# A change to a kernel

A Trainium2 kernel in raw Bass. Each change is traced through the code before it is run; then its result is given, and at the end why.

## The inputs

The reference program's inputs, by name, type and shape:

~~~text
x: float32 [8, 512, 2048]
ctx_4096: float32 [8, 512, 2048]
L0_ffn_W: float32 [2048, 2048]
L0_ffn_bias: float32 [2048]
L0_ffn_A: float32 [16, 16, 2048]
L0_ffn_Bf: float32 [16, 2048, 16]
L0_ffn_coeffs: float32 [16]
L0_ffn_scales: float32 [16]
~~~

## The kernel

This version passes the check below. Parts that the changes do not touch are left out, as marked.

~~~python
from contextlib import ExitStack
import numpy as np
import concourse.bass as bass
from concourse import mybir
F32 = mybir.dt.float32
F16 = mybir.dt.float16
I32 = mybir.dt.int32
ALU = mybir.AluOpType
ACT = mybir.ActivationFunctionType
AX = mybir.AxisListType
T = 128
BATCH, L, D = 8, 512, 2048
TB = L // T
WC = 512
CH = 256
CHUNKS = D // CH
N = BATCH * CHUNKS
SUB = CH // T
XB, VB, LB = 3, 2, 5
LAG, KQ, WR = 14, 4, 3
PW, PREPARED = 4, 8
TOPK = int(2 * np.log(L))
KEPT2 = TOPK - 8
NEG = -3.0e38
EPS = 1e-5
ROWS = BATCH * L
TILES = ROWS // T
OT = D // T
DB = D // T
EXPERTS, RANK = 16, 16
# ... lines 31 to 36 stand in the diff
LINKS, TILE_LINKS = 12, 9
def position_order():
    p = np.arange(T)
    return np.concatenate([p, 2 * T - 1 - p, 2 * T + p, L - 1 - p])
def transform_matrices():
    half = 2 * T
    at, lag = np.arange(T) + 0.5, np.arange(half)
    even, odd = np.arange(0, T, 2), np.arange(1, T, 2)
    cyc = 2 * np.pi * np.concatenate([even, odd]) / half
    neg = 2 * np.pi * (np.arange(T) + 0.5) / half
    nyquist = np.sin(np.pi * at)
# ... lines 48 to 64 stand in the diff
        return
    engine.wait_ge(sem, value)
def wait_apart(nc, engine, sem, value, cell):
    at_least(engine, sem, value)
    nc.vector.memset(cell, 0.0)
def inverse_root(nc, dve, veps, root, sq, out, gain, link, base):
    nc.vector.tensor_scalar(root.bitcast(I32), veps.bitcast(I32), -0.5, float(ROOT_BITS), ALU.mult, ALU.add
                            ).then_inc(link, 1)
    for i in range(3):
        last = i == 2
        at = base + 4 * i
        dve.wait_ge(link, at + 1)
        nc.vector.tensor_tensor(sq, root, root, ALU.mult).then_inc(link, 1)
        dve.wait_ge(link, at + 2)
        nc.vector.tensor_tensor(sq, sq, veps, ALU.mult).then_inc(link, 1)
        dve.wait_ge(link, at + 3)
        factor = gain if last else 1.0
        nc.vector.tensor_scalar(sq, sq, -0.5 * factor, 1.5 * factor, ALU.mult, ALU.add).then_inc(link, 1)
        dve.wait_ge(link, at + 4)
        op = nc.vector.tensor_tensor(out if last else root, root, sq, ALU.mult)
        if last:
            return op
        op.then_inc(link, 1)
def inverse_root_of_tile(nc, dve, veps, root, sq, out, gain, link, base):
    nc.vector.tensor_scalar(root.bitcast(I32), veps.bitcast(I32), -0.5, float(ROOT_BITS), ALU.mult, ALU.add
                            ).then_inc(link, 1)
    for i in range(3):
        last = i == 2
        factor = gain if last else 1.0
        at = base + 3 * i
        dve.wait_ge(link, at + 1)
        nc.vector.tensor_scalar(sq, root, root, veps, ALU.mult, ALU.mult).then_inc(link, 1)
        dve.wait_ge(link, at + 2)
        nc.vector.tensor_scalar(sq, sq, -0.5 * factor, 1.5 * factor, ALU.mult, ALU.add).then_inc(link, 1)
        dve.wait_ge(link, at + 3)
        op = nc.vector.tensor_scalar(out if last else root, sq, root, None, ALU.mult)
        if last:
            return op
        op.then_inc(link, 1)
class Shared:
    def __init__(self, nc, ctx, x, values, consts):
        sb = lambda name, shape, dt=F32: ctx.enter_context(nc.sbuf_tensor(name, shape, dt))
        sem = lambda name: ctx.enter_context(nc.semaphore(name))
# ... lines 108 to 118 stand in the diff
        self.ident_in = sem("ident_in")
        self.const_in = [sem(f"const_in{i}") for i in range(2)]
        self.x_in = [sem(f"x_in{i}") for i in range(XB)]
        self.v_in = [sem(f"v_in{i}") for i in range(VB)]
        self.last_in = [sem(f"last_in{i}") for i in range(LB)]
    def load_x(self, sp, n):
        sp.dma_start(self.xs[n % XB][:, :, :], chunk_of(self.x, n)).then_inc(self.x_in[n % XB], 16)
    def load_v(self, sp, n):
        sp.dma_start(self.vs[n % VB][:, :, :], chunk_of(self.values, n)).then_inc(self.v_in[n % VB], 16)
        sp.dma_start(self.last[n % LB][:, :], last_row_of(self.values, n).partition_broadcast(T)
                     ).then_inc(self.last_in[n % LB], 16)
# ... lines 130 to 136 stand in the diff
def chunk_of(dram, n):
    return dram[n // CHUNKS, :, columns_of(n)].rearrange("(k p) d -> p k d", p=T)
def parts_of(dram, n):
    return dram[n // CHUNKS, :, :, columns_of(n)].rearrange("k p d -> p k d")
def last_row_of(dram, n):
# ... lines 142 to 149 stand in the diff
    with ExitStack() as ctx:
        sb = lambda name, shape, dt=F32: ctx.enter_context(nc.sbuf_tensor(name, shape, dt))
        sem = lambda name: ctx.enter_context(nc.semaphore(name))
# ... lines 153 to 161 left out
        with ExitStack() as early:
            pre = lambda name, shape, dt=F32: early.enter_context(nc.sbuf_tensor(name, shape, dt))
# ... lines 164 to 166 left out
            p_hi = [pre(f"p_hi{i}", [T, D], F16) for i in range(2)]
            p_lo = [pre(f"p_lo{i}", [T, D], F16) for i in range(2)]
            p_hi_t = [pre(f"p_hi_t{i}", [T, DB, T], F16) for i in range(2)]
            p_lo_t = pre("p_lo_t", [T, DB, T], F16)
        b_in_sb = w_sb[:, 2:4, :].rearrange("p a d -> p (a d)").rearrange("p (e i r) -> p e i r", e=EXPERTS, i=OT)
        attn = sb("f_attn", [T, D])
        row_hi = sb("f_rowhi", [T, D], F16)
        row_lo = sb("f_rowlo", [T, D], F16)
        w_hi = [sb(f"f_whi{i}", [T, TB, KQ, T], F16) for i in range(WR)]
        w_lo = [sb(f"f_wlo{i}", [T, TB, KQ, T], F16) for i in range(WR)]
        h_hi = [sb(f"f_hhi{i}", [T, KQ, L], F16) for i in range(4)]
        h_lo = [sb(f"f_hlo{i}", [T, KQ, L], F16) for i in range(4)]
# ... lines 179 to 192 left out
        tq = sb("a_tq", [T, TB, CH])
        tv = sb("a_tv", [T, TB, CH])
        vk = [sb(f"a_vk{i}", [T, 5, CH]) for i in range(2)]
        uk = [sb(f"a_uk{i}", [T, 5, CH]) for i in range(2)]
        prod = sb("a_prod", [T, 4, CH])
        zu = sb("a_zu", [T, 4, CH])
        zv = sb("a_zv", [T, 4, CH])
        zf = sb("a_zf", [T, 4, CH])
        tu = sb("a_tu", [T, 4, CH])
        tw = sb("a_tw", [T, 4, CH])
        tf = sb("a_tf", [T, 4, CH])
# ... lines 204 to 220 stand in the diff
        corr = ps[:, 0:2, :, :].rearrange("p g j c -> p g (j c)")
        mask_set = sem("a_mask_set")
        q_normed = sem("a_q_normed")
# ... lines 224 to 247 left out
        top_b_found = sem("a_top_b_found")
        top_b_cut = sem("a_top_b_cut")
        all_marked = sem("a_all_marked")
# ... lines 251 to 259 stand in the diff
        w0_used = sem("a_w0_used")
        z_paired = sem("a_z_paired")
        z_added = sem("a_z_added")
# ... lines 263 to 265 left out
        last_raised = sem("a_last_raised")
# ... lines 267 to 344 left out
        def finished_group(w):
            at = product_window(w - 1)
            return 4 * at[0] + at[1] // 2 if at and at[1] % 2 else None
        @block.sync
        def _(sp):
            def load_x(n):
                if n < N:
                    at_least(sp, q_mm, 2 * (n - XB + 1))
                    shared.load_x(sp, n)
            def load_v(n):
                if n >= N:
                    return
                at_least(sp, v_mm, 2 * (n - VB + 1))
                at_least(sp, z_added, n - LB + 1)
                shared.load_v(sp, n)
# ... lines 360 to 368 left out
            def load_attn(r, early):
# ... lines 370 to 374 left out
                cols = slice(0, D) if r % TB else slice(0, D - CH) if early else slice(D - CH, D)
                sp.wait_ge(parts_out, 16 * (CHUNKS * (r // TB + 1) - (r % TB == 0 and early)))
                sp.dma_start(attn[:, cols], part_rows[r * T:(r + 1) * T, cols]).then_inc(attn_in, 16)
# ... lines 378 to 383 stand in the diff
            def store_h(r):
                sp.wait_ge(hi_done, r + 1)
                sp.dma_start(hrow[0, r * T:(r + 1) * T, :], row_hi[:, :]).then_inc(h_out, 16)
# ... lines 387 to 396 left out
            def load_weights(u):
# ... lines 398 to 401 left out
                for dst, source in ((w_hi, whi), (w_lo, wlo)):
                    sp.dma_start(dst[u % WR][:, :, :, :].rearrange("p a k o -> p (a k o)"),
                                 source[:, o, q].rearrange("p a k o -> p (a k o)")).then_inc(w_in[u % WR], 16)
            def load_h(b, q):
                if b >= BATCH:
                    return
                unit_read(16 * (b - 1) + 12 + q)
                sp.wait_ge(h_out, 32 * TB * (b + 1))
                cols = slice(q * KQ * T, (q + 1) * KQ * T)
                for dst, part in ((h_hi, 0), (h_lo, 1)):
                    sp.dma_start_transpose(dst[q][:, :, :], hrow[part, b * L:(b + 1) * L, cols]).then_inc(h_in[q], 16)
            def load_group(g):
# ... lines 414 to 422 left out
                sp.dma_start(x1p[:, :, :], x1s[b * L:(b + 1) * L, cols].rearrange("(i p) d -> p i d", p=T)
# ... lines 424 to 456 left out
            def load_first_rows(k, dst):
                sp.dma_start(dst, x_rows[k * T:(k + 1) * T, :]).then_inc(px_in[k], 16)
            shared.load_v(sp, 0)
            shared.load_fold(sp)
            load_first_rows(0, rows[0][:, :])
            load_first_rows(1, rows[1][:, :])
            load_first_rows(2, w_sb[:, 0, :])
# ... lines 464 to 470 stand in the diff
            per = EXPERTS // ER
            for h in range(ER):
                for vec, dst in ((coeffs, mix), (scales, mix2)):
                    part = vec[h * per:(h + 1) * per].unsqueeze(1).broadcast_to([per, RANK])
                    sp.dma_start(dst[:, h:h + 1], part.unsqueeze(2)).then_inc(mix_in, 16)
# ... lines 476 to 483 left out
            for w in range(windows + 1):
                r, g, at = row_tile(w), finished_group(w), product_window(w)
# ... lines 486 to 494 left out
                if at:
# ... lines 496 to 501 left out
                    store_group(g)
                    load_group(g + 1)
                if row_tile(w - 1) is not None:
# ... lines 505 to 510 stand in the diff
                    load_tile(2 * w - 4 + PW)
                    turn_high(2 * w - 3)
                    store_low(2 * w - 4)
# ... lines 514 to 520 left out
                if at:
                    load_weights(unit + 3)
                load_v(w + 3)
                if w == LAG - 1:
# ... lines 525 to 532 stand in the diff
                    load_tile(2 * w - 3 + PW)
                    store_low(2 * w - 3)
                if PREPARED + 1 <= w < PREPARED + 1 + TB:
                    for n in range(TB * (w - PREPARED - 1), TB * (w - PREPARED)):
                        sp.dma_start(wscale[n * T:(n + 1) * T].unsqueeze(1), down[:, n:n + 1]).then_inc(scale_out, 16)
                if 1 <= w <= N:
# ... lines 539 to 541 left out
                if at and at[1] == 7:
                    load_h(at[0] + 1, 3)
            sp.wait_ge(out_out, 16 * 4 * BATCH)
        @block.tensor
        def _(pe):
            def fold_matmul(pair, j, k, source):
                return nc.tensor.matmul(ps[:, pair, j, :], fold[:, k, :], source, start=True, stop=True)
# ... lines 549 to 563 left out
            def queries(n):
# ... lines 565 to 569 left out
                    pe.wait_ge(out_moved, n - 1)
                fold_matmul(2, 0, 0, q[:, 0, :])
                fold_matmul(2, 1, 2, q[:, 3, :]).then_inc(q_mm, 1)
                if n < 2:
# ... lines 574 to 602 stand in the diff
                    pe.wait_ge(q_used, 2 * (n + 2))
                else:
                    pe.wait_ge(out_moved, n)
                lags(2, 0, w0_mm)
            def correlate(n):
                pe.wait_ge(prod_added, 2 * (n + 1))
                at_least(pe, w1_used, 2 * n)
                for g in range(SUB):
                    for cls in range(2):
                        for k in range(2):
                            mm = nc.tensor.matmul(corr[:, g, cls * 2 * T:(cls + 1) * 2 * T],
                                                  prod[:, 2 * k + cls, g * T:(g + 1) * T],
                                                  inv[:, cls, k, :], start=(k == 0), stop=(k == 1))
                    mm.then_inc(corr_mm, 1)
            def output(n):
                if n + 2 < N:
# ... lines 619 to 623 left out
                for j, z in enumerate((zu, zf)):
                    for i, (k0, s0, k1, s1) in enumerate(((0, 0, 3, 3), (2, 1, 1, 2))):
                        nc.tensor.matmul(ps[:, 2 + j, i, :], outm[:, k0, :], z[:, s0, :], start=True, stop=False)
                        mm = nc.tensor.matmul(ps[:, 2 + j, i, :], outm[:, k1, :], z[:, s1, :], start=False, stop=True)
                    mm.then_inc(out_mm, 1)
            def product(at, i):
                if at is None:
                    return
                b, part = at
                o, k = part // 2, 8 * (part % 2) + i
# ... lines 634 to 639 left out
                for t in range(TB):
# ... lines 641 to 647 left out
                    mm = nc.tensor.matmul(f_ps[:, t, :], h_lo[q][:, kq, rows_t], w_hi[u % WR][:, :, kq, :],
                                          start=False, stop=(k == DB - 1))
                    if k == DB - 1:
                        mm.then_inc(product_mm, 1)
                if kq == KQ - 1 and k < DB - 1:
                    mm.then_inc(w_read, 1)
            def turn_b(h):
                at_least(pe, b_weighted, h)
                turned_b = f_ps[:, :, :].rearrange("p a (i o) -> p (a i) o", o=T)
                for i in range(OT):
# ... lines 658 to 664 stand in the diff
                for h in range(ER):
                    mm = nc.tensor.matmul(f_ps[:, j, :], bt_sb[:, h, n * T:(n + 1) * T],
                                          a_sb[:, h, j * WC:(j + 1) * WC], start=(h == 0), stop=(h == ER - 1))
                mm.then_inc(delta_mm, 1)
            def fill(w, at, i):
                if i < 3 and 1 <= w <= PREPARED:
                    delta(2 * w - 2, i + 1)
                if 3 <= i < 7 and 1 <= w <= PREPARED:
                    delta(2 * w - 1, i - 3)
                if i == 7 and w < PREPARED:
                    delta(2 * w, 0)
                product(at, i)
            pe.wait_ge(shared.const_in[0], 16)
# ... lines 678 to 711 stand in the diff
                    queries(w + 1)
                if w == 0:
                    pe.wait_ge(b_weighted, ER)
                    pe.wait_ge(a_in, 16)
                    fill(w, at, 7)
        @block.scalar
        def _(act):
            def copy(out, source, **how):
                return nc.scalar.activation(out, source, ACT.Copy, **how)
            def normalise(n):
                if n >= N:
                    return
                act.wait_ge(shared.x_in[n % XB], 16 * (n // XB + 1))
                at_least(act, stat_done, TB * (n // CHUNKS))
                gain = stat[:, n // CHUNKS % 2]
                for k in range(TB):
                    op = nc.scalar.activation(xs[n % XB][:, k, :], xs[n % XB][:, k, :], ACT.Identity,
                                              bias=gain[:, 1, k:k + 1], scale=gain[:, 0, k:k + 1])
                op.then_inc(q_normed, 1)
            def double_last(n):
                if n >= N:
                    return
                act.wait_ge(shared.last_in[n % LB], 16 * (n // LB + 1))
# ... lines 735 to 741 stand in the diff
                    return
                k = m % (2 * TB)
                row = rows[w % 2]
                act.wait_ge(rows_in[w % 2], 16 * rows_job(w))
                copy(row[:, :], row[:, :], accum_out=row_sums[:, k:k + 1]).then_inc(rows_summed, 1)
                act.wait_ge(rows_summed, m + 1)
                copy(minus_mean[:, k:k + 1], row_sums[:, k:k + 1], scale=-1.0 / D).then_inc(mean_known, 1)
# ... lines 749 to 751 left out
            def move_spectrum(n, dst, mm, moved, patched):
                act.wait_ge(mm, 2 * n + 1)
                copy(dst[:, 1:3, :], ps[:, 2, :, :])
                copy(dst[:, 0, :], ps[:, 2, 0, :]).then_inc(moved, 1)
                act.wait_ge(mm, 2 * n + 2)
                copy(dst[:, 3, :], ps[:, 3, 0, :], scale=rows_but_0[:, 0:1])
                copy(dst[:, 4, :], ps[:, 3, 1, :])
                act.wait_ge(moved, n + 1)
                copy(dst[0:1, 1, :], ps[0:1, 3, 0, :]).then_inc(patched, 1)
            def move_values(n):
                at_least(act, w0_used, 2 * (n - 1))
# ... lines 763 to 773 stand in the diff
                    act.wait_ge(corr_mm, SUB * n + g + 1)
# ... lines 775 to 788 stand in the diff
                act.wait_ge(corr_folded, min(n + 2, N))
                copy(skew[:, :, :], ps[:, 2:4, 1, :]).then_inc(out_copied, 1)
            def row_normalise(w, r):
                act.wait_ge(f_shift_done, r + 1)
                act.wait_ge(x1_out, 16 * (r + 1))
                nc.scalar.activation(rows[w % 2][:, :], rows[w % 2][:, :], ACT.Identity, bias=f_shift[:, 0:1],
                                     scale=f_gain[:, 0:1]).then_inc(h_done, 1)
            def row_high(w, r):
                act.wait_ge(h_done, r + 1)
                at_least(act, h_out, 32 * r)
                copy(row_hi[:, :], rows[w % 2][:, :]).then_inc(hi_done, 1)
# ... lines 800 to 806 left out
            def tile_scaled(n):
                q = n % PW
                act.wait_ge(pw_scale_known, n + 1)
                copy(w_sb[:, q, :], w_sb[:, q, :], scale=up[n % 2][:, 0:1]).then_inc(pw_scaled, 1)
            def tile_high(n):
# ... lines 812 to 814 left out
                copy(p_hi[n % 2][:, :], w_sb[:, n % PW, :]).then_inc(p_hi_done, 1)
# ... lines 816 to 824 left out
            for k, packed in enumerate(b_sb):
                h, i = k // 2, k % 2 * 8
                copy(packed.rearrange("p a (i e r) -> p (a i) e r", e=EXPERTS // ER, r=RANK),
                     b_in_sb[:, h * EXPERTS // ER:(h + 1) * EXPERTS // ER, i:i + 8, :].rearrange("p e i r -> p i e r")
# ... lines 829 to 836 stand in the diff
                    tile_scaled(2 * w - 3)
                    tile_high(2 * w - 3)
                if w < N:
# ... lines 840 to 842 left out
                if w < N:
                    exponents(w)
                if w + 1 < N:
                    move_values(w + 1)
# ... lines 847 to 856 stand in the diff
                    row_normalise(w, r)
                    row_high(w, r)
                if 0 < w <= PREPARED:
# ... lines 860 to 862 left out
        def _(pool):
            def pairs(t):
                return t.rearrange("p (a j) c -> p j a c", j=2)
            def add(whole, part, op):
                return nc.gpsimd.tensor_tensor(whole, whole, part, op)
            def fold_values(n):
                if n >= N:
                    return
                v = vs[n % VB]
                pool.wait_ge(shared.v_in[n % VB], 16 * (n // VB + 1))
                at_least(pool, u_mm, 2 * n)
                by_half = pairs(v[:, :, :])
                nc.gpsimd.tensor_tensor(tv[:, 0:2, :], by_half[:, 0], by_half[:, 1], ALU.add).then_inc(v_paired, 1)
                pool.wait_ge(v_paired, n + 1)
                pool.wait_ge(doubled, n + 1)
                add(tv[:, 0:2, :], twice[:, :].unsqueeze(1).broadcast_to([T, 2, CH]), ALU.subtract
                    ).then_inc(v_lowered, 1)
                pool.wait_ge(v_lowered, n + 1)
                nc.gpsimd.tensor_tensor(tv[:, 2:4, :], by_half[:, 0], by_half[:, 1], ALU.subtract
# ... lines 882 to 884 left out
                nc.gpsimd.tensor_tensor(v[:, 0:2, :], by_half[:, 0], by_half[:, 1], ALU.add)
                nc.gpsimd.tensor_tensor(v[:, 2:4, :], by_half[:, 0], by_half[:, 1], ALU.subtract
                                        ).then_inc(v_folded, 1)
            def fold_queries(n):
                if n >= N:
# ... lines 890 to 893 left out
                nc.gpsimd.tensor_tensor(tq[:, 0:2, :], q[:, 0:2, :], q[:, 2:4, :], ALU.add)
                nc.gpsimd.tensor_tensor(tq[:, 2:4, :], q[:, 0:2, :], q[:, 2:4, :], ALU.subtract
# ... lines 896 to 898 left out
                nc.gpsimd.tensor_tensor(q[:, 0:2, :], by_half[:, 0], by_half[:, 1], ALU.add)
                nc.gpsimd.tensor_tensor(q[:, 2:4, :], by_half[:, 0], by_half[:, 1], ALU.subtract
                                        ).then_inc(q_folded, 1)
            def add_products(n):
                pool.wait_ge(q_used, 2 * (n + 1))
                add(prod[:, 0:2, :], term[:, 0:2, :], ALU.add).then_inc(prod_added, 1)
                add(prod[:, 2:4, :], term[:, 2:4, :], ALU.subtract).then_inc(prod_added, 1)
            def add_upper(n):
                pool.wait_ge(w1_used, 2 * (n + 1))
                add(zu[:, 0:2, :], tu[:, 0:2, :], ALU.add).then_inc(zu_added, 1)
                add(zu[:, 2:4, :], tu[:, 2:4, :], ALU.subtract)
                pool.wait_ge(zu_added, n + 1)
                pool.wait_ge(last_raised, n + 1)
                add(zu[0:1, 0, :], last[n % LB][0:1, :], ALU.add).then_inc(zu_raised, 1)
            def add_lower(n):
                pool.wait_ge(w0_used, 2 * (n + 1))
                add(zv[:, 0:2, :], tw[:, 0:2, :], ALU.add)
                add(zv[:, 2:4, :], tw[:, 2:4, :], ALU.subtract).then_inc(z_paired, 1)
                add(zf[:, 0:2, :], tf[:, 0:2, :], ALU.add).then_inc(zf_added, 1)
                add(zf[:, 2:4, :], tf[:, 2:4, :], ALU.subtract)
                pool.wait_ge(zf_added, n + 1)
                add(zf[0:1, 0, :], last[n % LB][0:1, :], ALU.add)
                pool.wait_ge(z_paired, n + 1)
                pool.wait_ge(zu_raised, n + 1)
                add(zu[:, 0:2, :], zv[:, 0:2, :], ALU.add)
                add(zu[:, 2:4, :], zv[:, 2:4, :], ALU.add).then_inc(z_added, 1)
            def add_row(w, r):
                pool.wait_ge(rows_in[w % 2], 16 * rows_job(w))
                pool.wait_ge(attn_in, 16 * (r + r // TB + 2))
                add(rows[w % 2][:, :], attn[:, :], ALU.add).then_inc(row_added, 1)
            def add_bias(g):
                pool.wait_ge(x1p_in, 16 * (g + 1))
                pool.wait_ge(bias_in, 16 * (g + 1))
                add(x1p[:, :, :], bias_sb[:, :].unsqueeze(1).broadcast_to([T, TB, WC]), ALU.add
                    ).then_inc(bias_added, 1)
            def add_group(g):
                pool.wait_ge(bias_added, g + 1)
                for t in range(TB):
                    pool.wait_ge(y_done, TB * g + t + 1)
                    add(x1p[:, t, :], y[:, t, :], ALU.add).then_inc(y_added, 1)
# ... lines 939 to 941 left out
            def tile_low(n):
                pool.wait_ge(p_hi_done, n + 1)
                at_least(pool, p_lo_turned, 16 * (n - 1))
                nc.gpsimd.tensor_tensor(p_lo[n % 2][:, :], w_sb[:, n % PW, :], p_hi[n % 2][:, :], ALU.subtract
# ... lines 946 to 951 left out
            for w in range(windows + 1):
                r, g, at = row_tile(w), finished_group(w), product_window(w)
                if 0 < w < N:
# ... lines 955 to 957 left out
                if 1 <= w <= N:
# ... lines 959 to 961 left out
                if 1 <= w <= N:
# ... lines 963 to 969 left out
                if at and at[1] % 2 == 0:
                    add_bias(4 * at[0] + at[1] // 2)
        @block.vector
        def _(dve):
            def product(out, a, b):
                return nc.vector.tensor_tensor(out, a, b, ALU.mult)
            def multiply_queries(n):
                v = vk[n % 2]
                dve.wait_ge(v_patched, n + 1)
                at_least(dve, corr_mm, SUB * n)
                at_least(dve, z_added, n - 1)
                dve.wait_ge(q_mm, 2 * n + 1)
                product(prod[:, 0:2, :], ps[:, 2, :, :], v[:, 0:3:2, :])
                product(term[:, 2:4, :], ps[:, 2, :, :], v[:, 3:5, :]).then_inc(q_used, 1)
# ... lines 984 to 995 stand in the diff
                dve.wait_ge(w1_mm, 2 * n + 1)
                dve.wait_ge(u_patched, n + 1)
                product(zu[:, 0:2, :], ps[:, 0, :, :], u[:, 0:3:2, :])
                product(zu[:, 2:4, :], ps[:, 0, :, :], u[:, 3:5, :]).then_inc(w1_used, 1)
                dve.wait_ge(w1_mm, 2 * n + 2)
                product(tu[:, 0:2, :], ps[:, 1, :, :], u[:, 3:5, :])
                product(tu[:, 2:4, :], ps[:, 1, :, :], u[:, 1:3, :]).then_inc(w1_used, 1)
            def multiply_lower(n):
                u, v = uk[n % 2], vk[n % 2]
                at_least(dve, z_added, n)
                dve.wait_ge(w0_mm, 2 * n + 1)
                product(zv[:, 0:2, :], ps[:, 2, :, :], v[:, 0:3:2, :])
                product(zv[:, 2:4, :], ps[:, 2, :, :], v[:, 3:5, :])
                product(zf[:, 0:2, :], ps[:, 2, :, :], u[:, 0:3:2, :])
                product(zf[:, 2:4, :], ps[:, 2, :, :], u[:, 3:5, :]).then_inc(w0_used, 1)
                dve.wait_ge(w0_mm, 2 * n + 2)
                dve.wait_ge(prod_added, 2 * min(n + 2, N))
                product(tw[:, 0:2, :], ps[:, 3, :, :], v[:, 3:5, :])
                product(tw[:, 2:4, :], ps[:, 3, :, :], v[:, 1:3, :])
                product(tf[:, 0:2, :], ps[:, 3, :, :], u[:, 3:5, :])
                product(tf[:, 2:4, :], ps[:, 3, :, :], u[:, 1:3, :]).then_inc(w0_used, 1)
            def part_corr(n):
                dve.wait_ge(odd_moved, SUB * (n + 1))
                even, odd = corr[:, :, 0:2 * T], corr[:, :, 2 * T:4 * T]
                nc.vector.tensor_tensor(odd, even, side[:, :, :], ALU.subtract)
                nc.vector.tensor_tensor(even, even, side[:, :, :], ALU.add).then_inc(corr_folded, 1)
            def largest(n):
                wait_apart(nc, dve, corr_folded, n + 1, idle[:, 0:1])
                for g in range(SUB):
                    op = nc.vector.max(top_a[:, g, :], corr[:, g, :])
                op.then_inc(top_a_found, 1)
                dve.wait_ge(top_a_found, n + 1)
                for g in range(SUB):
                    op = nc.vector.tensor_scalar(minus_max[:, g:g + 1], top_a[:, g, 0:1], -1.0, None, ALU.mult)
                op.then_inc(max_negated, 1)
            def choose(n):
                for g in range(SUB):
                    wait_apart(nc, dve, exp_done, SUB * n + g + 1, idle[:, 1 + g:2 + g])
                    nc.vector.match_replace(corr[:, g, :], top_a[:, g, :], corr[:, g, :], NEG).then_inc(first_marked, 1)
                for g in range(SUB):
                    wait_apart(nc, dve, first_marked, SUB * n + g + 1, idle[:, 3 + g:4 + g])
                    nc.vector.max(top_b[:, g, :], corr[:, g, :]).then_inc(top_b_found, 1)
                dve.wait_ge(top_b_found, SUB * (n + 1))
                nc.vector.memset(top_b[:, :, KEPT2:8], NEG).then_inc(top_b_cut, 1)
                wait_apart(nc, dve, top_b_cut, n + 1, idle[:, 5:6])
                for g in range(SUB):
# ... lines 1042 to 1053 stand in the diff
                    return
                gain, column = stat[:, (m // TB + 1) % 2, :, m % TB:m % TB + 1], slice(m % (2 * TB), m % (2 * TB) + 1)
                dve.wait_ge(rows_done, m + 1)
                at_least(dve, stat_done, m)
                nc.vector.tensor_scalar(s_veps[:, :], squares[:, column], 1.0 / D, EPS, ALU.mult, ALU.add
# ... lines 1059 to 1063 left out
                nc.vector.tensor_scalar(gain[:, 1, :], minus_mean[:, column], gain[:, 0, :], None, ALU.mult
                                        ).then_inc(stat_done, 1)
            def part_output(n):
                dve.wait_ge(out_copied, n + 1)
                at_least(dve, parts_out, 16 * n)
                by_sign = so[:, :, :].rearrange("p (j s) c -> p s j c", s=2)
                even, odd = ps[:, 2:4, 0, :], skew[:, :, :]
                nc.vector.tensor_tensor(by_sign[:, 0], even, odd, ALU.add)
                nc.vector.tensor_tensor(by_sign[:, 1], even, odd, ALU.subtract).then_inc(out_moved, 1)
            def row_statistics(w, r):
# ... lines 1074 to 1080 left out
                nc.vector.tensor_scalar(f_veps[:, :], f_mv[:, 1:2], EPS, None, ALU.add).then_inc(f_var_done, 1)
            def row_gain(r):
# ... lines 1083 to 1086 left out
                nc.vector.tensor_scalar(f_shift[:, :], f_mv[:, 0:1], f_gain[:, 0:1], -1.0, ALU.mult, ALU.mult
                                        ).then_inc(f_shift_done, 1)
            def row_low(w, r):
                dve.wait_ge(hi_done, r + 1)
                at_least(dve, h_out, 32 * r)
                nc.vector.tensor_tensor(row_lo[:, :], rows[w % 2][:, :], row_hi[:, :], ALU.subtract).then_inc(lo_done, 1)
# ... lines 1093 to 1103 left out
            def first_gain():
# ... lines 1105 to 1109 left out
                nc.vector.tensor_scalar(veps[:, :], x_mv[:, :, 1], EPS, None, ALU.add).then_inc(x_var_done, 1)
                dve.wait_ge(x_var_done, 1)
                inverse_root(nc, dve, veps[:, :], root[:, :], sq[:, :], stat[:, 0, 0, :], 1.0, x_link, 0
                             ).then_inc(x_link, 1)
                dve.wait_ge(x_link, LINKS + 1)
                nc.vector.scalar_tensor_tensor(out=stat[:, 0, 1, :], in0=x_mv[:, :, 0], scalar=-1.0,
                                               in1=stat[:, 0, 0, :], op0=ALU.mult, op1=ALU.mult).then_inc(x_link, 1)
            def weigh(h):
                dve.wait_ge(b_turned, h + 1)
                by_row = bt_sb[:, h, :].rearrange("e (p i) -> e i p", i=OT)
                nc.vector.tensor_scalar(by_row, f_ps[:, :, :].rearrange("p a (i o) -> p (a i) o", o=T), mix[:, h:h + 1],
                                        None, ALU.mult).then_inc(b_weighted, 1)
            def tile_add(n, j):
# ... lines 1123 to 1125 left out
                part = w_sb[:, n % PW, j * WC:(j + 1) * WC]
                nc.vector.tensor_tensor(part, part, f_ps[:, j, :], ALU.add).then_inc(pw_added, 1)
            def tile_scale(n):
# ... lines 1129 to 1135 left out
                nc.vector.tensor_scalar(inverse2[:, :].bitcast(I32), floor2[:, :].bitcast(I32), -1.0,
                                        float(INV_BITS), ALU.mult, ALU.add).then_inc(pw_link, 1)
                dve.wait_ge(pw_link, 3 * n + 3)
                at_least(dve, pw_scaled, n - 1)
                nc.vector.tensor_scalar(down[:, n:n + 1], floor2[:, :], 1.0 / (W_SCALE * H_SCALE), None, ALU.mult)
                nc.vector.tensor_scalar(up[n % 2][:, :], inverse2[:, :], W_SCALE, None, ALU.mult
                                        ).then_inc(pw_scale_known, 1)
            for k, source in enumerate((rows[0][:, :], rows[1][:, :], w_sb[:, 0, :], w_sb[:, 1, :])):
                first_statistics(k, source)
            first_gain()
            for w in range(windows + 1):
                r, g = row_tile(w), finished_group(w)
                if g is not None:
                    scale_group(g)
# ... lines 1150 to 1156 stand in the diff
                close_statistics(w)
                if row_tile(w - 1) is not None:
                    row_low(w - 1, row_tile(w - 1))
                if 1 <= w <= N:
# ... lines 1161 to 1164 left out
                if w == 0:
                    dve.wait_ge(mix_in, 32 * ER)
                    nc.vector.tensor_tensor(mix[:, :], mix[:, :], mix2[:, :], ALU.mult).then_inc(mixed, 1)
                    dve.wait_ge(mixed, 1)
                    weigh(0)
                if w < N:
# ... lines 1171 to 1176 stand in the diff
                    tile_scale(2 * w - 2)
                    for j in range(TB - 1):
                        tile_add(2 * w - 1, j)
# ... lines 1180 to 1182 left out
                if 1 <= w <= N:
# ... lines 1184 to 1186 left out
def program(nc, x, values, W, bias, A, Bf, coeffs, scales, consts, out):
    parts = nc.dram_tensor("parts_scratch", [BATCH, 4, T, D], F32, kind="Internal").ap()
    x1s = nc.dram_tensor("x1_scratch", [ROWS, D], F32, kind="Internal").ap()
    hrow = nc.dram_tensor("h_scratch", [2, ROWS, D], F16, kind="Internal").ap()
    whi = nc.dram_tensor("whi_scratch", [T, D // WC, DB // KQ, TB, KQ, T], F16, kind="Internal").ap()
    wlo = nc.dram_tensor("wlo_scratch", [T, D // WC, DB // KQ, TB, KQ, T], F16, kind="Internal").ap()
    wscale = nc.dram_tensor("wscale_scratch", [D], F32, kind="Internal").ap()
    with ExitStack() as ctx:
        shared = Shared(nc, ctx, x, values, consts)
        flow(nc, shared, x, W, A, Bf, coeffs, scales, parts, x1s, hrow, bias, whi, wlo, wscale, out)
_INS = ["x", "ctx_4096", "L0_ffn_W", "L0_ffn_bias", "L0_ffn_A", "L0_ffn_Bf", "L0_ffn_coeffs", "L0_ffn_scales"]
def kernel(**inputs):
# ... lines 1199 to 1201 left out
    arrays, args, consts = {}, [], {}
    for name in _INS:
        a = np.asarray(inputs[name])
        if name in ("x", "ctx_4096"):
            a = a[:, position_order()]
        a = np.ascontiguousarray(a)
# ... lines 1208 to 1216 stand in the diff
    return r.results[0]["out_0_dram"][:, np.argsort(position_order())]
~~~

## The check

Each version is built for the chip and then run in the instruction-level simulator with its race detector on. The run must end, and the outputs must be finite and agree with the reference within bounds. A version can fail by a data race, a semaphore race, a deadlock, NaN or inf, wrong values, a read of memory that it has not written, or a refusal by the build. The simulator fills memory that was never written with NaN and refuses most reads of bytes that still belong to an earlier tile.

## Change 1, to the kernel above

~~~diff
--- before.py
+++ after.py
@@ -31,6 +31,7 @@
 ER = EXPERTS * RANK // T
 W_SCALE = 2.0 ** 14
 H_SCALE = 2.0 ** 10
+LAG_SCALE = 2.0 ** 12
 EXP_BITS = 0x7F800000
 INV_BITS = 0x7F000000
 ROOT_BITS = 0x5F3759DF
@@ -48,17 +49,19 @@
     fold = np.stack([np.cos(np.outer(at, cyc)), np.sin(np.outer(at, cyc)),
                      np.cos(np.outer(at, neg)), np.sin(np.outer(at, neg))])
     fold[1][:, 0] = nyquist
-    lag_cyc = np.stack([np.cos(np.outer(lag[:T], cyc)), np.sin(np.outer(lag[:T], cyc))])
-    lag_cyc[1][:, 0] = -np.cos(np.pi * lag[:T])
-    lag_neg = np.stack([np.cos(np.outer(lag, neg)), np.sin(np.outer(lag, neg))]).reshape(2, 2, T, T)
+    lags = np.stack([np.cos(np.outer(lag, cyc)), np.sin(np.outer(lag, cyc)),
+                     np.cos(np.outer(lag, neg)), np.sin(np.outer(lag, neg))])
+    lags[1][:, 0] = -np.cos(np.pi * lag)
+    lags = lags.reshape(4, 2, T, T).transpose(2, 1, 0, 3)
+    high = lags.astype(np.float16)
+    low = (lags - high).astype(np.float16)
     inv = 2 * np.stack([[np.cos(np.outer(w, lag)), np.sin(np.outer(w, lag))] for w in (cyc, neg)]) / L
     inv[0, 0, 0] /= 2
     inv[0, 1, 0] = np.cos(np.pi * lag) / L
-    out = np.stack([m.T / half for m in fold])
+    out = np.stack([m.T / (half * LAG_SCALE) for m in fold])
     out[0][0] /= 2
     out[1][0] /= 2
-    return {"fold": fold.transpose(1, 0, 2), "lag_cyc": lag_cyc.transpose(1, 0, 2),
-            "lag_neg": lag_neg.transpose(2, 0, 1, 3), "inv": inv.transpose(2, 0, 1, 3),
+    return {"fold": fold.transpose(1, 0, 2), "lags": np.stack([high, low], axis=1), "inv": inv.transpose(2, 0, 1, 3),
             "out": out.transpose(1, 0, 2), "ident": np.eye(T)}
 def at_least(engine, sem, value):
     if isinstance(value, int) and value <= 0:
@@ -108,11 +111,9 @@
         self.x, self.values, self.consts = x, values, consts
         self.stat = sb("stat", [T, 2, 2, TB])
         self.fold = sb("fold", [T, 4, T])
-        self.lag_cyc = sb("lag_cyc", [T, 2, T])
-        self.lag_neg = sb("lag_neg", [T, 2, 2, T])
+        self.lags = sb("lags", [T, 2, 2, 4, T], F16)
         self.inv = sb("inv", [T, 2, 2, 2 * T])
         self.outm = sb("outm", [T, 4, T])
-        self.ident = sb("ident", [T, T])
         self.xs = [sb(f"xs{i}", [T, TB, CH]) for i in range(XB)]
         self.vs = [sb(f"vs{i}", [T, TB, CH]) for i in range(VB)]
         self.last = [sb(f"last{i}", [T, CH]) for i in range(LB)]
@@ -130,7 +131,7 @@
     def load_fold(self, sp):
         sp.dma_start(self.fold[:], self.consts["fold"]).then_inc(self.const_in[0], 16)
     def load_matrices(self, sp):
-        for name, dst in (("inv", self.inv), ("lag_cyc", self.lag_cyc), ("lag_neg", self.lag_neg), ("out", self.outm)):
+        for name, dst in (("inv", self.inv), ("lags", self.lags), ("out", self.outm)):
             sp.dma_start(dst[:], self.consts[name]).then_inc(self.const_in[1], 16)
 def columns_of(n):
     return slice((n % CHUNKS) * CH, (n % CHUNKS + 1) * CH)
@@ -142,8 +143,7 @@
     return dram[n // CHUNKS, 3 * T, columns_of(n)]
 def flow(nc, shared, x, W, A, Bf, coeffs, scales, parts, x1s, hrow, bias, whi, wlo, wscale, out):
     x_rows = x.rearrange("b l d -> (b l) d")
-    stat, fold, lag_cyc, lag_neg, inv, outm, ident = (
-        shared.stat, shared.fold, shared.lag_cyc, shared.lag_neg, shared.inv, shared.outm, shared.ident)
+    stat, fold, lag_mat, inv, outm = shared.stat, shared.fold, shared.lags, shared.inv, shared.outm
     xs, vs, last = shared.xs, shared.vs, shared.last
     part_rows = parts.rearrange("b k p d -> (b k p) d")
     windows = CHUNKS * (BATCH - 1) + LAG + CHUNKS
@@ -204,17 +204,18 @@
         term = tf
         wts = sb("a_wts", [T, SUB, L])
         side = sb("a_side", [T, SUB, 2 * T])
-        wt = sb("a_wt", [T, TB, CH])
-        w_even = sb("a_w_even", [T, 2, CH])
-        w_odd = sb("a_w_odd", [T, 2, CH])
+        w_row = sb("a_w_row", [T, 2, SUB, L], F16)
+        w_lag = sb("a_w_lag", [T, 2, SUB * TB, T], F16)
         b_sb = [zu[:, :, :], zv[:, :, :], zf[:, :, :], tu[:, :, :]]
         so = sb("a_so", [T, TB, CH])
+        ident = so[:, 0, 0:T]
         twice = sb("a_twice", [T, CH])
         skew = side
         top_a = sb("a_top_a", [T, SUB, 8])
         top_b = sb("a_top_b", [T, SUB, 8])
         minus_max = sb("a_minus_max", [T, SUB])
         total = sb("a_total", [T, SUB])
+        total_down = sb("a_total_down", [T, SUB])
         share = sb("a_share", [T, SUB])
         ps = ctx.enter_context(nc.psum_tensor("a_ps", [T, 4, 2, CH], F32))
         f_ps = ctx.enter_context(nc.psum_tensor("f_ps", [T, TB, WC], F32))
@@ -251,9 +252,9 @@
         kept = sem("a_kept")
         share_known = sem("a_share_known")
         scaled = sem("a_scaled")
-        turned = sem("a_turned")
-        wt_moved = sem("a_wt_moved")
-        w_folded = sem("a_w_folded")
+        total_scaled = sem("a_total_scaled")
+        w_low = sem("a_w_low")
+        w_turned = sem("a_w_turned")
         w1_mm = sem("a_w1_mm")
         w1_used = sem("a_w1_used")
         w0_mm = sem("a_w0_mm")
@@ -378,6 +379,12 @@
             def store_parts(n):
                 sp.wait_ge(out_moved, n + 1)
                 sp.dma_start(parts_of(parts, n), so[:, :, :]).then_inc(parts_out, 16)
+            def turn_weights(n):
+                at_least(sp, w0_mm, 2 * n)
+                for part, written in enumerate((scaled, w_low)):
+                    sp.wait_ge(written, SUB * (n + 1))
+                    sp.dma_start_transpose(w_lag[:, part, :, :], w_row[:, part, :, :].rearrange("p g l -> p (g l)")
+                                           ).then_inc(w_turned, 16)
             def store_x1(w, r):
                 sp.wait_ge(row_added, r + 1)
                 sp.dma_start(x1s[r * T:(r + 1) * T, :], rows[w % 2][:, :]).then_inc(x1_out, 16)
@@ -464,7 +471,7 @@
             load_first_rows(3, w_sb[:, 1, :])
             shared.load_x(sp, 0)
             shared.load_matrices(sp)
-            sp.dma_start(ident[:, :], shared.consts["ident"]).then_inc(shared.ident_in, 16)
+            sp.dma_start(ident, shared.consts["ident"]).then_inc(shared.ident_in, 16)
             shared.load_v(sp, 1)
             shared.load_x(sp, 1)
             sp.dma_start(b_in_sb, Bf.rearrange("e (p i) r -> p e (i r)", i=OT)).then_inc(b_in, 16)
@@ -505,6 +512,9 @@
                     store_h(row_tile(w - 1))
                 if w > PREPARED:
                     load_rows(w + 1)
+                if at and at[1] == 7:
+                    for q in range(2):
+                        load_h(at[0] + 1, q)
                 if made:
                     store_high(2 * w - 4)
                     turn_low(2 * w - 4)
@@ -525,8 +535,9 @@
                     for q in range(4):
                         load_h(0, q)
                 if at and at[1] == 7:
-                    for q in range(3):
-                        load_h(at[0] + 1, q)
+                    load_h(at[0] + 1, 2)
+                if w < N:
+                    turn_weights(w)
                 if made:
                     store_high(2 * w - 3)
                     turn_low(2 * w - 3)
@@ -574,29 +585,18 @@
                     pe.wait_ge(u_patched, n + 1)
                 fold_matmul(3, 0, 1, q[:, 2, :])
                 fold_matmul(3, 1, 3, q[:, 1, :]).then_inc(q_mm, 1)
-            def turn(n):
-                for g in range(SUB):
-                    pe.wait_ge(scaled, SUB * n + g + 1)
-                    if g == 0:
-                        pe.wait_ge(kept, SUB * (n + 1))
-                    for k in range(TB):
-                        mm = nc.tensor.transpose(ps[:, k // 2, k % 2, g * T:(g + 1) * T],
-                                                 wts[:, g, k * T:(k + 1) * T], ident[:, :])
-                mm.then_inc(turned, 1)
             def lags(pair, h, mm_done):
                 for k in range(2):
-                    half = T // 2
-                    nc.tensor.matmul(ps[0:half, pair + k, 0, :], lag_cyc[:, k, 0:half], w_even[:, h, :],
-                                     start=True, stop=True)
-                    nc.tensor.matmul(ps[half:T, pair + k, 0, :], lag_cyc[:, k, half:T], w_odd[:, h, :],
-                                     start=True, stop=True)
-                    for j in range(2):
-                        mm = nc.tensor.matmul(ps[:, pair + k, 1, :], lag_neg[:, k, j, :], wt[:, 2 * h + j, :],
-                                              start=(j == 0), stop=(j == 1))
+                    for cls in range(2):
+                        for j in range(2):
+                            for constant, part in ((0, 0), (0, 1), (1, 0)):
+                                mm = nc.tensor.matmul(ps[:, pair + k, cls, :], lag_mat[:, constant, j, 2 * cls + k, :],
+                                                      w_lag[:, part, 2 * h + j::TB, :],
+                                                      start=(j == 0 and constant + part == 0),
+                                                      stop=(j == 1 and constant == 1))
                     mm.then_inc(mm_done, 1)
             def upper_lags(n):
-                pe.wait_ge(w_folded, n + 1)
-                pe.wait_ge(wt_moved, 2 * (n + 1))
+                pe.wait_ge(w_turned, 32 * (n + 1))
                 lags(0, 1, w1_mm)
             def lower_lags(n):
                 if n + 1 < N:
@@ -658,7 +658,7 @@
                     if i % 8 == 0:
                         pe.wait_ge(b_packed, 2 * h + i // 8 + 1)
                     packed = b_sb[2 * h + i // 8].rearrange("p a (i o) -> p (a i) o", o=T)
-                    mm = nc.tensor.transpose(turned_b[:, i, :], packed[:, i % 8, :], ident[:, :])
+                    mm = nc.tensor.transpose(turned_b[:, i, :], packed[:, i % 8, :], ident)
                 mm.then_inc(b_turned, 1)
             def delta(n, j):
                 at_least(pe, pw_added, TB * (n - 1) + j + 1)
@@ -678,34 +678,31 @@
             values(0)
             upper(0)
             queries(0)
-            pe.wait_ge(shared.const_in[1], 16 * 4)
+            pe.wait_ge(shared.const_in[1], 16 * 3)
             pe.wait_ge(shared.ident_in, 16)
             turn_b(0)
             for w in range(windows):
                 at = product_window(w)
-                if 1 <= w <= N:
-                    turn(w - 1)
                 fill(w, at, 0)
+                fill(w, at, 1)
                 if 1 <= w <= N:
                     upper_lags(w - 1)
-                fill(w, at, 1)
-                if 1 <= w <= N:
                     lower_lags(w - 1)
                 fill(w, at, 2)
                 if w < N:
                     correlate(w)
                 fill(w, at, 3)
+                fill(w, at, 4)
                 if w + 1 < N:
                     values(w + 1)
                 if w == 0:
                     turn_b(1)
-                fill(w, at, 4)
+                fill(w, at, 5)
                 if w + 1 < N:
                     upper(w + 1)
-                fill(w, at, 5)
+                fill(w, at, 6)
                 if 1 <= w <= N:
                     output(w - 1)
-                fill(w, at, 6)
                 if w > 0:
                     fill(w, at, 7)
                 if w + 1 < N:
@@ -735,7 +732,7 @@
                 at_least(act, v_lowered, n)
                 copy(twice[:, :], last[n % LB][:, :], scale=2.0).then_inc(doubled, 1)
                 act.wait_ge(doubled, n + 1)
-                copy(last[n % LB][0:1, :], last[n % LB][0:1, :], scale=float(L)).then_inc(last_raised, 1)
+                copy(last[n % LB][0:1, :], last[n % LB][0:1, :], scale=L * LAG_SCALE).then_inc(last_raised, 1)
             def statistics(w):
                 m = stats_tile(w)
                 if m is None:
@@ -763,11 +760,6 @@
                 move_spectrum(n, vk[n % 2], v_mm, v_moved, v_patched)
             def move_upper(n):
                 move_spectrum(n, uk[n % 2], u_mm, u_moved, u_patched)
-            def move_lags(n):
-                act.wait_ge(turned, n + 1)
-                at_least(act, w0_mm, 2 * n)
-                for h in range(2):
-                    copy(wt[:, 2 * h:2 * h + 2, :], ps[:, h, :, :]).then_inc(wt_moved, 1)
             def part_corr(n):
                 at_least(act, out_moved, n - 1)
                 for g in range(SUB):
@@ -775,14 +767,15 @@
                     copy(side[:, g, :], corr[:, g, 2 * T:4 * T]).then_inc(odd_moved, 1)
             def exponents(n):
                 act.wait_ge(max_negated, n + 1)
-                at_least(act, turned, n)
+                at_least(act, kept, SUB * n)
                 for g in range(SUB):
                     nc.scalar.activation(wts[:, g, :], corr[:, g, :], ACT.Exp, bias=minus_max[:, g:g + 1]
                                          ).then_inc(exp_done, 1)
             def scale(n):
+                at_least(act, w_turned, 32 * n)
                 for g in range(SUB):
                     act.wait_ge(share_known, SUB * n + g + 1)
-                    copy(wts[:, g, :], wts[:, g, :], scale=share[:, g:g + 1]).then_inc(scaled, 1)
+                    copy(w_row[:, 0, g, :], corr[:, g, :], scale=share[:, g:g + 1]).then_inc(scaled, 1)
             def copy_output(n):
                 act.wait_ge(out_mm, 2 * (n + 1))
                 at_least(act, out_moved, n)
@@ -829,8 +822,6 @@
                      ).then_inc(b_packed, 1)
             for w in range(windows):
                 r = row_tile(w)
-                if 1 <= w <= N:
-                    move_lags(w - 1)
                 normalise(w + 2)
                 statistics(w)
                 if 1 < w <= PREPARED + 1:
@@ -847,10 +838,10 @@
                 double_last(w + 2)
                 if w + 1 < N:
                     move_upper(w + 1)
+                if w < N:
+                    scale(w)
                 if 0 < w <= PREPARED:
                     tile_scaled(2 * w - 2)
-                if w < N:
-                    scale(w)
                 if 1 <= w <= N:
                     copy_output(w - 1)
                 if r is not None:
@@ -984,12 +975,6 @@
                 dve.wait_ge(q_mm, 2 * n + 2)
                 product(prod[:, 2:4, :], ps[:, 3, :, :], v[:, 1:3, :])
                 product(term[:, 0:2, :], ps[:, 3, :, :], v[:, 3:5, :]).then_inc(q_used, 1)
-            def fold_lags(n):
-                dve.wait_ge(wt_moved, 2 * (n + 1))
-                at_least(dve, w0_mm, 2 * n)
-                high = wt[:, :, :].rearrange("p (h j) c -> p j h c", j=2)[:, 1]
-                nc.vector.tensor_tensor(w_even[:, :, :], ps[:, 0:2, 0, :], high, ALU.add)
-                nc.vector.tensor_tensor(w_odd[:, :, :], ps[:, 0:2, 0, :], high, ALU.subtract).then_inc(w_folded, 1)
             def multiply_upper(n):
                 u = uk[n % 2]
                 at_least(dve, out_mm, 2 * n)
@@ -1042,12 +1027,22 @@
                     nc.vector.match_replace(corr[:, g, :], top_b[:, g, :], corr[:, g, :], NEG).then_inc(all_marked, 1)
                 for g in range(SUB):
                     dve.wait_ge(all_marked, SUB * n + g + 1)
-                    nc.vector.scalar_tensor_tensor(out=wts[:, g, :], in0=corr[:, g, :], scalar=NEG, in1=wts[:, g, :],
+                    nc.vector.scalar_tensor_tensor(out=corr[:, g, :], in0=corr[:, g, :], scalar=NEG, in1=wts[:, g, :],
                                                    op0=ALU.is_le, op1=ALU.mult, accum_out=total[:, g:g + 1]
                                                    ).then_inc(kept, 1)
                 for g in range(SUB):
                     dve.wait_ge(kept, SUB * n + g + 1)
-                    nc.vector.reciprocal(share[:, g:g + 1], total[:, g:g + 1]).then_inc(share_known, 1)
+                    nc.vector.tensor_scalar(total_down[:, g:g + 1], total[:, g:g + 1], 1.0 / LAG_SCALE, None, ALU.mult
+                                            ).then_inc(total_scaled, 1)
+                for g in range(SUB):
+                    dve.wait_ge(total_scaled, SUB * n + g + 1)
+                    nc.vector.reciprocal(share[:, g:g + 1], total_down[:, g:g + 1]).then_inc(share_known, 1)
+            def weights_low(n):
+                for g in range(SUB):
+                    dve.wait_ge(scaled, SUB * n + g + 1)
+                    nc.vector.scalar_tensor_tensor(out=w_row[:, 1, g, :], in0=corr[:, g, :], scalar=share[:, g:g + 1],
+                                                   in1=w_row[:, 0, g, :], op0=ALU.mult, op1=ALU.subtract
+                                                   ).then_inc(w_low, 1)
             def close_statistics(w):
                 m = stats_tile(w - 1)
                 if m is None:
@@ -1150,7 +1145,6 @@
                 if w < N:
                     multiply_queries(w)
                 if 1 <= w <= N:
-                    fold_lags(w - 1)
                     multiply_upper(w - 1)
                 if 1 < w <= PREPARED + 1:
                     tile_scale(2 * w - 3)
@@ -1171,6 +1165,7 @@
                     part_corr(w)
                     largest(w)
                     choose(w)
+                    weights_low(w)
                 if w == 0:
                     weigh(1)
                 if 0 < w <= PREPARED:
@@ -1208,9 +1203,9 @@
         arrays[f"in_{name}_dram"] = a
         args.append(nc.dram_tensor(f"in_{name}_dram", a.shape, mybir.dt.from_np(a.dtype), kind="ExternalInput").ap())
     for name, a in transform_matrices().items():
-        a = np.ascontiguousarray(a.astype(np.float32))
+        a = np.ascontiguousarray(a if a.dtype == np.float16 else a.astype(np.float32))
         arrays[f"const_{name}_dram"] = a
-        consts[name] = nc.dram_tensor(f"const_{name}_dram", a.shape, F32, kind="ExternalInput").ap()
+        consts[name] = nc.dram_tensor(f"const_{name}_dram", a.shape, mybir.dt.from_np(a.dtype), kind="ExternalInput").ap()
     out = nc.dram_tensor("out_0_dram", (BATCH, L, D), F32, kind="ExternalOutput").ap()
     program(nc, *args, consts, out)
     r = _run(nc, [arrays], core_ids=[0])
~~~

### Trace

1. Hunks in order.
- Constants: `LAG_SCALE`; `lag_cyc`/`lag_neg` become one fp16 `lags` with high and low parts; `out` is divided by `LAG_SCALE`.
- Shared buffers: `lags` [T,2,2,4,T] F16 is added; the `ident` buffer goes and `ident` becomes `so[:, 0, 0:T]`. `const_in[1]` gets three increments.
- Flow buffers: `w_row`, `w_lag` and `total_down` come; `wt`, `w_even` and `w_odd` go. Semaphores `total_scaled`, `w_low` and `w_turned` replace `turned`, `wt_moved` and `w_folded`.
- SP: `turn_weights(w)` is added; `load_h` for q 0 and 1 moves up.
- PE: `turn` goes, `lags` is rewritten and the `fill` calls shift.
- ACT: `move_lags` goes; `scale` reads `corr`, writes `w_row` and moves ahead of `tile_scaled(2w-2)`.
- DVE: `fold_lags` goes; kept weights land in `corr`; `weights_low` is added.
- The host keeps fp16 dtypes.

2. Is the constant laid out as it is indexed? `lags.reshape(4, 2, T, T).transpose(2, 1, 0, 3)` gives (p, j, matrix, frequency). Stacking on axis 1 gives (p, part, j, matrix, frequency), which is the tile shape. `lag_mat[:, constant, j, 2 * cls + k, :]` picks cos/sin by k and cyc/neg by cls, in the order of the stack. The old code folded the second 128 lags by the sign of even and odd frequencies; evaluating the same functions at lags 128 to 255 equals that. The Nyquist column `-np.cos(np.pi * lag)` has period 2, so it agrees too.

3. Does the transpose deliver lag-major weights? The source is [128, 1024] with column g*512 + k*128 + p. By the form of `load_h`, the destination is out[p, g*4+k, c]. `w_lag[:, part, 2 * h + j::TB, :]` for h=1, j=0 takes blocks 2 and 6, so the 256 columns are (g, c), matching the channel order. A 3-D moving operand into a 256-column output has the same form as `w_hi[u % WR][:, :, kq, :]` into `f_ps[:, t, :]`. The dtype is 2-byte, the destination is SBUF and the partitions are 128, which meet the Trainium skill's DMA transpose constraints.

4. Do two transposing streams meet? `turn_weights` and `load_h` both issue on `sp`. The bodies of `turn_high` and `turn_low` are left out, but they are called in the SP program. No other printed engine issues a DMA transpose.

5. Values. `share` is 4096/total, so weights reach at most 4096 and fit fp16. The low part is corr*share minus the high part. The products are high*high, high*low and low*high; only low*low is dropped. `z` is thus 4096 times larger, `L * LAG_SCALE` raises the last row to match, and `half * LAG_SCALE` divides it out. The kept step computes (corr <= NEG)*wts, zero elsewhere, as before.

6. PSUM. Each pair of `ps` is 2*256*4 = 2048 bytes, one bank; `corr` g is bank g. Can ACT `scale` and DVE meet in a bank? `share_known` is raised only after the `total_scaled` loop has waited for `kept` of both g. After that DVE touches PSUM only in `weights_low`, g=0 after `scaled` SUB*n+1, while ACT may be in bank 1. g=1 waits for `scaled` SUB*n+2. They stay apart. Each new DVE instruction has one PSUM tensor input, the other being `wts` or `w_row` in SBUF; outputs into PSUM are fp32.

7. Does PE overwrite `corr` too soon? Banks 0 and 1 are next written by `upper_lags(n)` behind `w_turned` 32*(n+1). That needs both transposes, so both `w_low` increments, so the last read of `corr`. `correlate(n+1)` waits for `w1_used` 2*(n+1). In `lags` each bank's cls 0 group ends before cls 1 starts, so a second `start` clears no open group.

8. WAR on the new buffers. First trip n=0: no waits are needed. n=1: `scale` waits `w_turned` 32, so both reads of `w_row` and the DVE read before them are over. `turn_weights(1)` waits `w0_mm` 2, the end of `lower_lags(0)`; PE matmuls complete in order, so the upper reads are over too. n=63 follows the same counts. Both DMAs share `w_turned`, but only full totals of 32 are awaited and the next pair cannot issue before that total, through `scaled`. `wts` is rewritten after `kept` SUB*n; DVE is its only reader.

9. `ident` inside `so`: are its readers finished before `part_output(0)`? `turn_b(1)` sits in PE window 0, `output(0)` in window 1. DVE waits `out_copied`, which ACT raises after `out_mm` 2. Ordered. The `ident` load is awaited through `ident_in`; the `const_in[1]` wait is now 16*3 for three loads.

10. DVE–ACT deadlock? `weights_low(w)` waits for ACT `scale(w)`. ACT precedes it with `move_upper(w+1)`, which needs PE `upper(w+1)` after fill 5. Fills 3 to 5 issue `delta(2w-1, 0..2)`, waiting `pw_added` for tile 2w-2. `tile_add(2w-2, ...)` is not printed; it belongs to the lines before `part_corr`, since only tile 2w-1 appears after it. `tile_scaled(2w-2)` needs `tile_scale(2w-2)`, which DVE runs after `weights_low(w)`; the swap puts `scale(w)` first, which breaks that cycle. Fill 7's delta needs `tile_add(2w-1, 0)`, after `weights_low`, but `upper(w+1)` precedes fill 7. At w=0, `turn_b(1)` needs `weigh(0)`, which precedes `part_corr(0)`.

11. SP order. `turn_weights(w)` blocks SP until `w_low(w)`. Later SP work in the window includes `store_high(2w-3)`, `load_tile`, and the lines that store parts; `part_output(w-1)` is after `weights_low(w)` in ACT/DVE order, so nothing printed before `w_low(w)` waits on them. `load_h(.., 2)` comes before it and needs units through k=11, which is fill 3; fill 3 depends on `correlate(w)`, not on `w_low(w)`. q=0 and 1 need units 12 and 13, finished in part 6.

12. Could the earlier `load_h` wait on a later store? It needs `h_out` 32*TB*(b+1), and the batch's last row tile appears to be stored in this same window by `store_h(row_tile(w - 1))`, just ahead. Whether the low half is in `store_h` is in left-out lines 387 to 396. The DVE `row_low(w-1)` comes early in window w, which suits a `store_h` that sends both halves. If the low store stood in lines 514 to 520, SP would hang. This stays open.

13. Space: removed 1+2+0.5+4+2+2 = 11.5 KiB, added 12 KiB and a few bytes. The total cannot be formed from the printed lines.

14. Every traced line closes. The riskiest new access is PE overwriting `corr` in banks 0 and 1 after DVE and ACT now read it late; `pe.wait_ge(w_turned, 32 * (n + 1))` closes it. The residual risks are the unseen low store and SP blocking, which would hang. The forecast is a pass.

Verdict before the run: it passes the check (chance of passing: 77 in 100).

### Result

The version passed the check.

## Why change 1 passed

A near version deadlocked:

~~~text
DeadlockException: Deadlock detected!
simulate(): machine quiescent with 25 timeline(s) still parked — deadlock:
  core 0 I-103: parked on SemWait { wait: SyncWait { sync_type: semaphore, id: 144, ant_name: Some("a_scaled"), wait_mode: sem_ge_imm, wait_value: Some(4), wait_reg: None }, receive_overhead_ns: 0 }
  core 0 I-14903: parked on SemWait { wait: SyncWait { sync_type: semaphore, id: 189, ant_name: Some("p_w_scale_known"), wait_mode: sem_ge_imm, wait_value: Some(1), wait_reg: None }, receive_overhead_ns: 8 }
[cut]
~~~

From that version to this one:

~~~diff
--- before.py
+++ after.py
@@ -839,8 +839,8 @@
                 if w + 1 < N:
                     move_upper(w + 1)
+                if w < N:
+                    scale(w)
                 if 0 < w <= PREPARED:
                     tile_scaled(2 * w - 2)
-                if w < N:
-                    scale(w)
                 if 1 <= w <= N:
                     copy_output(w - 1)
~~~

The risky place is the ACT order in a window: `scale(w)` must come before `tile_scaled(2 * w - 2)`. On DVE the added `weights_low(w)` waits for `scaled`, and `tile_scale(2 * w - 2)` stands after it. On ACT, `tile_scaled(2 * w - 2)` waits for `pw_scale_known`, which `tile_scale` raises. With `scale(w)` placed first, ACT raises `scaled` without needing anything that follows `weights_low(w)`.

The near version has the two calls the other way round. At w = 1, ACT stops in `tile_scaled(0)`, the wait on `p_w_scale_known` for 1 in the message. `scale(1)` is then never issued, so DVE stays in `weights_low(1)`, short of `tile_scale(0)`. The message's wait on `a_scaled` for 4 fits SP's `turn_weights(1)`, since SUB*(1+1) = 4. DVE's own wait would be for 3 and is likely in the cut part.

The rule comes from the code and the message: each engine takes its program in order, so two engines must not each wait for work queued behind the other's wait.

The old order was safe in the passing kernel, because DVE there did not wait for `scaled`.

On a chip. No chip run of this version is shown, and a pass in the simulator leaves that open.

The trace in hindsight. The forecast was right. Step 10 decided it: it found that "the swap puts `scale(w)` first, which breaks that cycle", which is the fault of the near version.

Step 14 is false in "Every traced line closes": step 12 ended with "This stays open". The riskiest place it named, the overwrite of `corr`, is closed by the `w_turned` wait; the near version broke at the ACT order instead. Step 6 is false in "Each new DVE instruction has one PSUM tensor input": the `tensor_scalar` into `total_down` and the `reciprocal` read only SBUF, though no new DVE instruction has more than one PSUM input, so its conclusion stands.

Step 10 placed `tile_add(2w-2, ...)` by inference from left-out lines. Steps 4, 11 and 12 rested partly on unseen lines for transposes, part stores and the low half of `store_h`. The completed run settles the doubts of steps 11 and 12 about a hang. Recounting the waits, bytes and shapes gave the same numbers.

To carry over. When a change adds a wait on one engine for another engine's result, list what each engine has queued before and after its side of that wait, and check that neither needs work behind the other's wait, as with `weights_low` and `tile_scaled` here.
